# A change to a kernel

A Trainium2 kernel in Tile for eight cores. Each change is traced through the code before it is run; then its result is given, and at the end why.

## The reference

~~~python
import numpy as np
import jax
import jax.numpy as jnp
def _softmax(x, axis=-1):
    return jax.nn.softmax(x, axis=axis)
def _gelu(x):
    return jax.nn.gelu(x, approximate=True)
def _silu(x):
    return jax.nn.silu(x)
def _sigmoid(x):
    return jax.nn.sigmoid(x)
def _layernorm(x, axis=-1, eps=1e-05):
    m = jnp.mean(x, axis=axis, keepdims=True)
    v = jnp.var(x, axis=axis, keepdims=True)
    return (x - m) / jnp.sqrt(v + eps)
def _scatter_add(tgt, idx, src, axis=0):
    return tgt.at[idx].add(src)
def _segment_sum(src, seg, n):
    return jax.ops.segment_sum(src, seg, n)
kernel_name = 'mk_seq_postln_d1_jaxref_r8_450cb3'
def setup_float32(seed: int=0):
    np.random.seed(seed)
    _w = jnp.asarray
    def _L0_attn_setup():
        import jax, jax.numpy as jnp
        import numpy as np
        import math
        EMBED_DIM = 128
        NUM_HEADS = 16
        HEAD_DIM = EMBED_DIM // NUM_HEADS
        key = jax.random.key(0)
        ks = jax.random.split(key, 5)
        B, S, D = (2, 256, EMBED_DIM)
        s = 1.0 / math.sqrt(D)
        x = jax.random.normal(ks[0], (B, S, D), dtype=jnp.float32)
        W_qkv = jax.random.normal(ks[1], (3 * D, D), dtype=jnp.float32) * s
        b_qkv = jax.random.normal(ks[2], (3 * D,), dtype=jnp.float32) * 0.01
        W_out = jax.random.normal(ks[3], (D, D), dtype=jnp.float32) * s
        b_out = jax.random.normal(ks[4], (D,), dtype=jnp.float32) * 0.01
        return {'x': x, 'W_qkv': W_qkv, 'b_qkv': b_qkv, 'W_out': W_out, 'b_out': b_out}
    _L0_attn_in = _L0_attn_setup()
    def _L0_ffn_setup():
        import jax, jax.numpy as jnp
        import numpy as np
        TOP_K = 8
        key = jax.random.key(0)
        ks = jax.random.split(key, 6)
        B, S, D, F, E = (2, 128, 128, 64, 64)
        x = jax.random.normal(ks[0], (B, S, D), dtype=jnp.float32)
        centroids = jax.random.normal(ks[1], (E, D), dtype=jnp.float32) * 0.05
        expert_biases = jnp.zeros((E,), dtype=jnp.float32)
        Ws_up = jax.random.normal(ks[2], (D, F), dtype=jnp.float32) / np.sqrt(D)
        Ws_down = jax.random.normal(ks[3], (F, D), dtype=jnp.float32) / np.sqrt(F)
        W_up = jax.random.normal(ks[4], (E, D, F), dtype=jnp.float32) / np.sqrt(D)
        W_down = jax.random.normal(ks[5], (E, F, D), dtype=jnp.float32) / np.sqrt(F)
        return {'x': x, 'centroids': centroids, 'expert_biases': expert_biases, 'Ws_up': Ws_up, 'Ws_down': Ws_down, 'W_up': W_up, 'W_down': W_down}
    _L0_ffn_in = _L0_ffn_setup()
    _d = {'L0_attn_x': _L0_attn_in['x'], 'L0_attn_W_qkv': _L0_attn_in['W_qkv'], 'L0_attn_b_qkv': _L0_attn_in['b_qkv'], 'L0_attn_W_out': _L0_attn_in['W_out'], 'L0_attn_b_out': _L0_attn_in['b_out'], 'L0_ffn_centroids': _L0_ffn_in['centroids'], 'L0_ffn_expert_biases': _L0_ffn_in['expert_biases'], 'L0_ffn_Ws_up': _L0_ffn_in['Ws_up'], 'L0_ffn_Ws_down': _L0_ffn_in['Ws_down'], 'L0_ffn_W_up': _L0_ffn_in['W_up'], 'L0_ffn_W_down': _L0_ffn_in['W_down']}
    _x0 = _d['L0_attn_x']
    _d['L0_attn_x'] = jax.random.normal(jax.random.fold_in(jax.random.key(0), 1), (4, 1024, 128), dtype=_x0.dtype)
    del _x0
    return _d
def reference_float32(L0_attn_x, L0_attn_W_qkv, L0_attn_b_qkv, L0_attn_W_out, L0_attn_b_out, L0_ffn_centroids, L0_ffn_expert_biases, L0_ffn_Ws_up, L0_ffn_Ws_down, L0_ffn_W_up, L0_ffn_W_down):
    def _L0_attn_ref(x, W_qkv, b_qkv, W_out, b_out):
        import jax, jax.numpy as jnp
        import numpy as np
        import math
        EMBED_DIM = 128
        NUM_HEADS = 16
        HEAD_DIM = EMBED_DIM // NUM_HEADS
        B, S, D = x.shape
        H, Hd = (NUM_HEADS, HEAD_DIM)
        slopes = jnp.power(2.0, 8.0 * jnp.arange(0, -H, -1, dtype=jnp.float32) / H)
        qkv = x @ W_qkv.T + b_qkv
        qkv = qkv.reshape(B, S, 3, H, Hd).transpose(2, 0, 3, 1, 4)
        q, k, v = (qkv[0], qkv[1], qkv[2])
        scores = jnp.einsum('bhqd,bhkd->bhqk', q, k) / math.sqrt(Hd)
        pos = jnp.arange(S)
        rel = jnp.abs(pos[None, :] - pos[:, None]).astype(jnp.float32)
        bias = -slopes[:, None, None] * rel
        probs = jax.nn.softmax(scores + bias[None], axis=-1)
        out = jnp.einsum('bhqk,bhkd->bhqd', probs, v)
        out = out.transpose(0, 2, 1, 3).reshape(B, S, D)
        return out @ W_out.T + b_out
    def _L0_ffn_ref(x, centroids, expert_biases, Ws_up, Ws_down, W_up, W_down):
        import jax, jax.numpy as jnp
        import numpy as np
        TOP_K = 8
        B, S, D = x.shape
        E = centroids.shape[0]
        T = B * S
        xf = x.reshape(T, D)
        shared = jax.nn.silu(xf @ Ws_up) @ Ws_down
        aff = xf @ centroids.T
        biased = aff + expert_biases
        _, idx = jax.lax.top_k(biased, TOP_K)
        sel = jnp.take_along_axis(aff, idx, axis=1)
        w = jax.nn.sigmoid(sel)
        w = w / (jnp.sum(w, axis=-1, keepdims=True) + 1e-08)
        cw = jnp.zeros((T, E), dtype=x.dtype).at[jnp.arange(T)[:, None], idx].add(w)
        h = jax.nn.silu(jnp.einsum('td,edf->etf', xf, W_up))
        y = jnp.einsum('etf,efd->etd', h, W_down)
        routed = jnp.einsum('etd,te->td', y, cw)
        return (shared + routed).reshape(B, S, D)
    x = L0_attn_x
    x = _layernorm(x + _L0_attn_ref(x, L0_attn_W_qkv, L0_attn_b_qkv, L0_attn_W_out, L0_attn_b_out), axis=-1)
    x = _layernorm(x + _L0_ffn_ref(x, L0_ffn_centroids, L0_ffn_expert_biases, L0_ffn_Ws_up, L0_ffn_Ws_down, L0_ffn_W_up, L0_ffn_W_down), axis=-1)
    return x
_drawn_inputs = setup_float32
def setup_float32(seed=0):
    import zlib
    import numpy as np
    out = dict(_drawn_inputs(seed))
    spreads = {'L0_ffn_expert_biases': (0.0, 0.1)}
    factors = {}
    for name, (base, spread) in spreads.items():
        noise = np.random.default_rng([zlib.crc32(name.encode()), seed]).standard_normal(out[name].shape)
        drawn = base * np.exp(spread * noise) if base else spread * noise
        out[name] = jnp.asarray(drawn.astype(out[name].dtype))
    for name, factor in factors.items():
        out[name] = (out[name] * factor).astype(out[name].dtype)
    return out
def setup_inputs():
    return {k: jnp.asarray(v).astype(jnp.bfloat16) for k, v in setup_float32(0).items()}
def reference(**inputs):
    out = reference_float32(**{k: v.astype(jnp.float32) for k, v in inputs.items()})
    return jax.tree.map(lambda v: v.astype(jnp.bfloat16), out)
~~~

## The kernel

This version passes the check below. Parts that the changes do not touch are left out, as marked.

~~~python
from collections import deque
from itertools import chain
import numpy as np
import ml_dtypes
import concourse.bass as bass
import concourse.tile as tile
from concourse import mybir
from concourse.masks import make_identity
BF = mybir.dt.bfloat16
F32 = mybir.dt.float32
ACTF = mybir.ActivationFunctionType
ALU = mybir.AluOpType
AX = mybir.AxisListType
ET = mybir.EngineType
S = 1024
H = 16
E = 64
NQ = 512
GROUPS = [(0, 256), (256, 128), (384, 128)]
NA = 384
MOE_ORDER = {ET.PE, ET.Activation, ET.DVE}
KD = 9
KF = 32
RT8 = float(np.sqrt(8.0))
SHIFT = 40.0
SMAX = 96.0
RDEN_HI = float(np.exp(8.0 + SHIFT))
DEN_HI = float(np.exp(80.0))
DIST = [(SMAX + 8.0 + 24.0) * 2.0 ** (0.5 * h) for h in range(H)]
NB = 6
TORD = (3, 2, 1, 0)
def input_shard_spec():
    return {"L0_attn_x": (("core_a", "core_b"), None, None)}
def _bf(a):
    return np.asarray(a, dtype=np.float32).astype(ml_dtypes.bfloat16)
# ... lines 36 to 85 left out
    units, cur, used = [], [], 0
# ... lines 87 to 99 left out
def kernel(tc, ins, outs):
# ... lines 101 to 110 left out
    slope_d = nc.inline_tensor(
        np.concatenate([np.tile(slopes[None, :], (128, 1)), ((rows >= 0) & (rows < KD)).astype(np.float32)], axis=1), name="slope_tab"
# ... lines 113 to 116 left out
    cw_d = [nc.dram_tensor(f"cw_scratch{g}", [2, 32, n], BF) for g, (_, n) in enumerate(GROUPS[:-1])]
# ... lines 118 to 123 left out
    ):
        def st(shape, dt, name):
            return cst.tile(shape, dt, name=name)
# ... lines 127 to 129 left out
        idb = st([128, 128], BF, "idb")
# ... lines 131 to 139 left out
        ebias = st([128, E], BF, "ebias")
        wsu = st([128, 64], BF, "wsu")
        wsd = st([64, 128], BF, "wsd")
        wu = st([128, E, 64], BF, "wu")
        wd = st([128, 32, 128], BF, "wd")
# ... lines 145 to 181 left out
        attT2 = st([128, 1, 128], BF, "attT2")
# ... lines 183 to 194 left out
        pf = st([128, 128], F32, "pf")
        cvec = st([128, 3, 4], F32, "cvec")
        xT = st([128, S], BF, "xT")
        qT = st([128, 2, 4, NQ], BF, "qT")
        kT = st([128, 4, S], BF, "kT")
        wvo = st([128, 2, 128], BF, "wvo")
        x1 = st([128, 4, 128], F32, "x1")
        x1T = st([128, NQ], F32, "x1T")
        x1b = st([128, NQ], BF, "x1b")
        cwT = st([64, NQ], BF, "cwT")
        res = st([128, 4, 128], BF, "res")
        sel = st([64, E, 64], BF, "sel")
        cenT = st([128, 64], F32, "cenT")
        biasb = st([128, 128], F32, "biasb")
        cwb = [st([128, 32, n], BF, f"cwb{g}") for g, (_, n) in enumerate(GROUPS[:-1])]
        at = [st([128, n // 128, H, 8], BF, f"at{g}") for g, (_, n) in enumerate(GROUPS)]
        osb_all = st([128, 4, NQ], F32, "osb")
        osb = [osb_all[:, :, c0:c0 + n] for c0, n in GROUPS]
        def s_tile(name):
            return psS.tile([128, 2, 512], F32, name=name, tag="S")
        sus = []
        for g, (c0, n) in enumerate(GROUPS):
# ... lines 217 to 224 left out
        for i, (g, t, us, _, _) in enumerate(sus):
            for hh in range(2):
                if us[hh] is not None:
                    lastu[(g, t, hh)] = i
        def scores(i):
            g, t, us, _, _ = sus[i]
            tiles = []
            work = [[], []]
            for hh in range(2):
                if us[hh] is None:
                    tiles.append(None)
                    continue
                sp = s_tile("sp")
                tiles.append(sp)
                for kb, a, b, kind, off in us[hh][0]:
                    for e in range(2):
                        work[hh].append((sp[:, e, off:off + b - a], 32 * (2 * hh + e), kb, a, b, kind))
            for j in range(0, max(len(w) for w in work), 2):
                for hh in range(2):
                    for o, r0, kb, a, b, kind in work[hh][j:j + 2]:
                        kk = KD if kind == "d" else KF
                        nc.tensor.matmul(
                            o, lhsT=kT[r0:r0 + kk, t, kb * 128:(kb + 1) * 128],
                            rhs=qT[r0:r0 + kk, 1 if kind == "m" else 0, t, a:b],
                            start=True, stop=True,
                        )
            return tiles
        def exps(i, tiles):
            g, t, us, _, _ = sus[i]
            ps = []
            for hh in range(2):
                if us[hh] is None:
                    ps.append(None)
                    continue
                unit, used = us[hh]
                p = wk.tile([128, 2, 512], BF, name="p", tag="p", bufs=8)
                nc.scalar.activation(p[:, :, 0:used], tiles[hh][:, :, 0:used], ACTF.Exp, scale=float(1.0 / RT8))
                ps.append(p)
            return ps
        def masks(i, ps):
            g, t, us, _, _ = sus[i]
            for hh in range(2):
                if us[hh] is None:
                    continue
                hp = 4 * t + 2 * hh
                p = ps[hh]
                for kb, a, b, kind, off in us[hh][0]:
                    if kind == "d":
                        m0 = a - 128 * kb
                        nc.vector.tensor_mul(
                            p[:, :, off:off + b - a], p[:, :, off:off + b - a], mask[:, hp:hp + 2, m0:m0 + b - a]
                        )
        def exact_attention():
            dist = wk.tile([128, 1920], F32, name="dist", tag="dist", bufs=1)
            nc.sync.dma_start(out=dist[:], in_=dist_d[:, :])
            slope = wk.tile([128, H + 4], F32, name="slope", tag="slope", bufs=1)
            nc.sync.dma_start(out=slope[:], in_=slope_d[:, :])
            osx = wk.tile([32, H, 128], F32, name="osx", tag="osx", bufs=1)
            with tc.For_i(0, 4) as jj:
                with tc.For_i(0, 4) as t, tc.For_i(0, 4) as gi:
                    qm = wk.tile([128, 128], BF, name="xqm", tag="xqm", bufs=1)
# ... lines 286 to 289 left out
                    vt = wk.tile([128, 8, 32], BF, name="xvt", tag="xvt", bufs=1)
# ... lines 291 to 297 left out
                    sb = wk.tile([128, 2, 512], F32, name="xsb", tag="xsb", bufs=1)
# ... lines 299 to 302 left out
                    mx = wk.tile([128, 1], F32, name="xmx", tag="xmx")
                    nc.vector.tensor_reduce(mx[:], sb[:].rearrange("p a n -> p (a n)"), axis=AX.X, op=ALU.max)
                    nc.vector.tensor_scalar(mx[:], mx[:], -1.0 / RT8, None, op0=ALU.mult)
                    p = wk.tile([128, 2, 512], BF, name="p", tag="p", bufs=8)
                    nc.scalar.activation(p[:], sb[:], ACTF.Exp, bias=mx[:], scale=1.0 / RT8)
                    tp = psS.tile([128, 8, 128], BF, name="xtp", tag="S")
# ... lines 309 to 311 left out
                    p2 = wk.tile([128, 8, 128], BF, name="p", tag="p", bufs=8)
                    nc.vector.tensor_copy(p2[:], tp[:])
                    o = psO.tile([32, 128], F32, name="xo", tag="O")
# ... lines 315 to 319 left out
                for e in range(4):
                    nc.vector.tensor_copy(
                        osb_all[32 * e:32 * e + 32, :, bass.ds(jj * 128, 128)],
                        osx[:].rearrange("p (t g) q -> p t g q", g=4)[:, :, e, :],
                    )
            norm_t(0, 2, 4)
            for g in range(len(GROUPS) - 1):
                for _ in fill_post(g):
                    pass
            norm_t(2, 1, 4)
            for _ in pre_post(2):
                pass
        def norm_out(dn, j0, nt):
            stats = wk.tile([128, nt, 6], F32, name="stats2", tag="stats2")
            mv = wk.tile([128, nt, 2], F32, name="mv2", tag="mv2")
            for j in range(nt):
                nc.vector.bn_stats(stats[:, j, :], dn[:, j, :])
                nc.vector.bn_aggr(mv[:, j, :], stats[:, j, :])
            rstd = rstd_of(mv, nt)
            yield
            for j in range(nt):
                nc.vector.tensor_scalar(
                    res[:, j0 + j, :], dn[:, j, :], mv[:, j, 0:1], rstd[:, j:j + 1], op0=ALU.subtract, op1=ALU.mult
                )
        lastg = len(GROUPS) - 1
        mu = [(g, u) for g, (_, n) in enumerate(GROUPS) for u in range(n // 32)]
        dn_a = [None]
        dn_b = {}
        def shared(g0, c0, n, shs=None):
            sh = s_tile("sh")[0:64, 0, 0:n]
            nc.tensor.matmul(sh, lhsT=wsu[:], rhs=x1b[:, c0:c0 + n], start=True, stop=True)
            if shs is None:
                shs = wk.tile([64, n], BF, name=f"shs{g0}", tag=f"shs{g0}", bufs=1)
            nc.scalar.activation(shs[:], sh, ACTF.Silu)
            return shs
        def up(k, hs=None):
# ... lines 356 to 365 left out
            if hs is None:
                hs = wk.tile([128, npu, n], BF, name="hs", tag="hs", bufs=5)
# ... lines 368 to 383 left out
        def gate(k, hs, gs=None, bv=None):
            g, u = mu[k]
            c0, n = GROUPS[g]
            npu = 1024 // n
            if gs is None:
                gs = wk.tile([128, npu, n], BF, name="gs", tag="gs", bufs=4)
            if g < len(cwb):
                nc.vector.tensor_mul(gs[:], hs[:], cwb[g][:, u * npu:(u + 1) * npu, :])
            else:
                nc.vector.tensor_mul(gs[:], hs[:], bv)
            return gs
        def down(k, gs):
# ... lines 396 to 398 left out
            for i in range(npu):
                pr = u * npu + i
                if c0 < NA:
                    nc.tensor.matmul(
                        dn_a[0][:, c0:c0 + n], lhsT=wd[:, pr, :], rhs=gs[:, i, :], start=False, stop=(pr == 31),
                        skip_group_check=True,
                    )
                else:
                    nc.tensor.matmul(
                        dn_b[0][:, 0, :], lhsT=gs[:, i, :], rhs=wd[:, pr, :], start=False, stop=(pr == 31),
                        skip_group_check=True,
                    )
        oacc = {}
        def pvs(i, ps):
            g, t, us, fst, lst = sus[i]
            c0, n = GROUPS[g]
            if fst:
                oacc["turn"] ^= 1
# ... lines 417 to 446 left out
        with tc.manual_schedule(engines={ET.PE, ET.Activation, ET.DVE}):
            nc.scalar.activation(warm[:], warm[:], ACTF.Exp)
            wu0 = s_tile("wu0")
            def warm_up(k):
                for _ in range(k):
                    nc.tensor.matmul(wu0[:, 0, :], lhsT=zero[:, 0:128], rhs=zero[:], start=True, stop=True)
            warm_up(6)
            wT = psM.tile([128, 3, 128], BF, name="wT", tag="M")
# ... lines 455 to 463 left out
            for half in range(2):
# ... lines 465 to 474 left out
                if half == 0:
# ... lines 476 to 485 left out
                    k0 = psM.tile([128, 512], F32, name="k0", tag="M")
                    q0 = psO.tile([128, 512], F32, name="q0", tag="O")
# ... lines 488 to 495 left out
            def evac_k(t, ps, c0, a, b):
                nc.vector.scalar_tensor_tensor(
                    kT[:, t, c0 + a:c0 + b], ps[:, a:b], cvec[:, 0, t:t + 1], tabs[:, c0 + a:c0 + b], op0=ALU.add, op1=ALU.add
                )
            def proj_k(t, c0, ps):
                nc.tensor.matmul(ps, lhsT=wpad[:, 1, t, :], rhs=xT[:, c0:c0 + 512], start=True, stop=True)
                evac_k(t, ps, c0, 0, 512)
            def evac_q(t, ps, w, a, b):
                nc.vector.scalar_tensor_tensor(
                    qT[:, w, t, a:b], ps[:, a:b], cvec[:, 1 + w, t:t + 1], tabs[:, S + a:S + b],
                    op0=ALU.add, op1=ALU.add if w == 0 else ALU.subtract,
                )
            def evac_v(half, ps):
                nc.vector.tensor_copy(
                    vaug[:, half * 4:half * 4 + 4, :, 0:8], ps.rearrange("p (b h m) -> p b h m", b=4, m=8)
                )
            def proj_v(half, ps, late=False):
                for j in range(4):
                    kb = half * 4 + j
                    nc.tensor.matmul(
                        ps[:, j * 128:(j + 1) * 128], lhsT=xT[:, kb * 128:(kb + 1) * 128], rhs=wvo[:, 0, :], start=True, stop=True
                    )
                if not late:
                    evac_v(half, ps)
# ... lines 520 to 524 left out
            m1 = psM.tile([128, 512], F32, name="m1", tag="M")
# ... lines 526 to 529 left out
            def fill_setup():
                def k_step(t, c0):
                    ps = psM.tile([128, 512], F32, name="f", tag="M")
                    nc.tensor.matmul(ps[:], lhsT=wpad[:, 1, t, :], rhs=xT[:, c0:c0 + 512], start=True, stop=True)
                    yield
                    evac_k(t, ps[:], c0, 0, 512)
                    yield
                def q_step(t):
                    ps = psM.tile([128, 512], F32, name="f", tag="M")
                    nc.tensor.matmul(ps[:], lhsT=wpad[:, 0, t, :], rhs=xT[:, 0:512], start=True, stop=True)
                    yield
                    for w in range(2):
                        evac_q(t, ps[:], w, 0, 512)
                    yield
                def v_step():
                    ps = psM.tile([128, 512], F32, name="f", tag="M")
                    proj_v(1, ps[:], True)
                    yield
                    evac_v(1, ps[:])
                    yield
# ... lines 550 to 562 left out
                ps = psM.tile([128, 256], BF, name="f", tag="M")
# ... lines 564 to 568 left out
                bvr = wk.tile([128, 128], BF, name="bvr", tag="bvr")
                nc.vector.tensor_copy(bvr[:], bvc[:].broadcast_to([128, 128]))
                yield
                ps = psM.tile([128, 128], F32, name="f", tag="M")
# ... lines 573 to 577 left out
            def guard():
                onesb = tabs[:, S + NQ:].rearrange("p (t h) -> p t h", t=2)
                top = wk.tile([NB, 4], F32, name="gtop", tag="gtop")
                for i, sq in enumerate((sqq, sqk[:, :, 0:512], sqk[:, :, 512:1024])):
                    ps = psM.tile([NB, 512], F32, name="f", tag="M")
# ... lines 583 to 592 left out
                ps = psM.tile([1, 1], F32, name="f", tag="M")
# ... lines 594 to 597 left out
            def check():
                ps = s_tile("f")[0:1, 0, 0:128]
                nc.tensor.matmul(ps, lhsT=onef[:], rhs=dens[:].rearrange("p w j h o -> p (w j h o)"), start=True, stop=True)
                yield
                junk = wk.tile([1, 128], F32, name="junk", tag="junk", bufs=1)
                nc.vector.scalar_tensor_tensor(
                    junk[:], ps, 1.0, lim[:], op0=ALU.mult, op1=ALU.is_le, accum_out=flagi[:]
                )
            def norm_g(g, ta, tb, check_it=False):
                nt = GROUPS[g][1] // 128
                m = tb - ta
                ot = psM.tile([128, nt, m, 128], F32, name="ot", tag="M")
                for t in range(ta, tb):
                    for j in range(nt):
                        nc.tensor.transpose(ot[:, j, t - ta, :], osb[g][:, t, j * 128:(j + 1) * 128], idf[:])
                yield
                ov = ot[:].rearrange("p j t (g m) -> p j (t g) m", m=32)
                j0 = GROUPS[g][0] // 128
                rden = dens[:, 1, j0:j0 + nt, 4 * ta:4 * tb, :]
                nc.vector.reciprocal(rden, ov[:, :, :, 8:9])
                nc.vector.tensor_copy(dens[:, 0, j0:j0 + nt, 4 * ta:4 * tb, :], ov[:, :, :, 8:9])
                chk = check() if check_it else iter(())
                next(chk, None)
                nc.vector.tensor_mul(
                    at[g][:, :, 4 * ta:4 * tb, :], ov[:, :, :, 0:8], rden.broadcast_to([128, nt, 4 * m, 8])
                )
                next(chk, None)
            def norm_t(*a):
                for _ in norm_g(*a):
                    pass
            def norm_step(g, t):
                yield from norm_g(g, t, 4)
                yield
            def pre_post(g):
                nt = GROUPS[g][1] // 128
                yield from norm_g(g, 0, {0: 2, 1: 4, 2: 1}[g], g == 2)
                yield
                aT = psM.tile([128, nt, 128], BF, name="aT", tag="M")
                for j in range(nt):
                    nc.tensor.transpose(aT[:, j, :], at[g][:, j].rearrange("p h m -> p (h m)"), idb[:])
                yield
                attT = attT2 if g == 2 else wk.tile([128, nt, 128], BF, name="attT", tag="attT")
                nc.vector.tensor_copy(attT[:], aT[:])
                return attT
            def fill_post(g):
                c0, n = GROUPS[g]
                nt = n // 128
                j0 = c0 // 128
                if g == 2:
                    attT = attT2
                else:
                    attT = yield from pre_post(g)
                    yield
                z = psM.tile([128, nt, 128], F32, name="z", tag="M")
                for j in range(nt):
                    jj = j0 + j
                    nc.tensor.matmul(z[:, j, :], lhsT=xT[:, 128 * jj:128 * jj + 128], rhs=idb[:], start=True, stop=False)
                    nc.tensor.matmul(z[:, j, :], lhsT=attT[:, j, :], rhs=wvo[:, 1, :], start=False, stop=True)
                yield
                zsb = wk.tile([128, nt, 128], F32, name="zsb", tag="zsb")
                nc.vector.tensor_add(zsb[:], z[:], biasb[:].unsqueeze(1).broadcast_to([128, nt, 128]))
                stats = wk.tile([128, nt, 6], F32, name="stats", tag="stats")
                mv = wk.tile([128, nt, 2], F32, name="mv", tag="mv")
# ... lines 661 to 674 left out
                xt = psM.tile([128, nt, 128], F32, name="xt", tag="M")
# ... lines 676 to 681 left out
                af = psM.tile([128, nt, E], F32, name="af", tag="M")
# ... lines 683 to 687 left out
                sg = wk.tile([128, nt, E], F32, name="sg", tag="sg")
                nc.scalar.activation(sg[:], af[:], ACTF.Tanh, scale=0.5)
                bi = wk.tile([128, nt, E], F32, name="bi", tag="bi")
                nc.vector.tensor_add(bi[:], af[:], ebias[:].unsqueeze(1).broadcast_to([128, nt, E]))
                top = wk.tile([128, nt, 8], F32, name="top", tag="top")
                rep = wk.tile([128, nt, E], F32, name="rep", tag="rep")
# ... lines 694 to 698 left out
                msk = wk.tile([128, nt, E], F32, name="msk", tag="msk")
# ... lines 700 to 702 left out
                w2 = wk.tile([128, nt, E], F32, name="w2", tag="w2")
                nc.vector.tensor_scalar(sg[:], sg[:], 0.5, 0.5, op0=ALU.mult, op1=ALU.add)
                nc.vector.tensor_mul(w2[:], sg[:], msk[:])
                sm = wk.tile([128, nt, 1], F32, name="sm", tag="sm")
# ... lines 707 to 709 left out
                cw = wk.tile([128, nt, E], BF, name="cw", tag="cw")
# ... lines 711 to 715 left out
                cT = psM.tile([64, nt, 128], BF, name="cT", tag="M")
                for j in range(nt):
                    nc.tensor.transpose(cT[:, j, :], cw[:, j, :], idb[:])
                yield
                nc.vector.tensor_copy(cwT[:, c0:c0 + n], cT[:].rearrange("p j q -> p (j q)"))
                if g == 0:
                    spread(g)
                yield
            def spread(g):
                    c0, n = GROUPS[g]
                    nc.sync.dma_start(out=cw_d[g][:, :, :].rearrange("two i n -> i two n"), in_=cwT[:, c0:c0 + n])
                    for e2 in range(2):
                        nc.sync.dma_start(
                            out=cwb[g][64 * e2:64 * e2 + 64].rearrange("p i n -> p (i n)"),
                            in_=cw_d[g][e2].rearrange("i n -> (i n)").unsqueeze(0).partition_broadcast(64),
                        )
            def rstd_of(mv, nt):
                vpe = wk.tile([128, nt], F32, name="vpe", tag="vpe")
                nc.vector.tensor_scalar(vpe[:], mv[:, :, 1], 1e-5, None, op0=ALU.add)
                rstd = wk.tile([128, nt], F32, name="rstd", tag="rstd")
                nc.gpsimd.tensor_tensor(rstd[:], vpe[:], nhalf[:, 0:nt], op=ALU.pow)
                return rstd
            fills = deque([fill_setup(), guard()])
            def fill_step():
                while fills:
                    try:
                        next(fills[0])
                        return True
                    except StopIteration:
                        fills.popleft()
                return False
            def add_fill(gen):
                fills.append(gen)
            pend = deque()
            def retire():
                i, ps = pend.popleft()
                pvs(i, ps)
                g, t, _, _, lst = sus[i]
                if lst and (g, t) == (0, 2):
                    return norm_step(g, t)
                if lst and t == TORD[-1] and g < 2:
                    return fill_post(g)
                return iter(())
            oacc["bank"] = psO.tile([128, 2, 256], F32, name="o", tag="O")
            oacc["turn"] = 0
            oacc[0] = oacc["bank"][:, 1, :]
            def keep_busy(cols):
                while cols > 0:
                    n = oacc[0].shape[1]
                    nc.tensor.matmul(
                        oacc[0], lhsT=zero[:, 0:128], rhs=xT[:, 0:n], start="live" not in oacc, stop=True, skip_group_check=True
                    )
                    cols -= n
            for i in range(len(sus)):
                used = [u[1] for u in sus[i][2] if u is not None]
                span = sum(0.05 + u / 600.0 for u in used)
                light = i >= 13
                ps = exps(i, tiles)
                if len(pend) == 2:
                    add_fill(retire())
                if i == 0:
                    tiles = scores(1)
                keep_busy(1050.0 * span - sum(used) + (512 if light else 0) - (512 if 1 < i < 13 else 0))
                fill_step()
                fill_step()
                if 0 < i < len(sus) - 1:
                    tiles = scores(i + 1)
                if light:
                    fill_step()
                    fill_step()
                masks(i, ps)
                pend.append((i, ps))
            retire()
            add_fill(norm_step(2, 1))
            fill_step()
            keep_busy(512)
            fill_step()
            retire()
            fill_step()
            keep_busy(256)
            fill_step()
            ahead = [up(0)]
# ... lines 798 to 806 left out
        with tc.If(safe < 128, preferred_fallthrough_block=False):
            exact_attention()
            for k in range(2):
                up(k, ahead[k])
                gate(k, ahead[k], gated[k])
            shared("a", 0, NA, shs)
        with tc.manual_schedule(engines=MOE_ORDER):
            spread(1)
            def fill_out(g):
                c0, n = GROUPS[g]
                ds = wk.tile([128, n], F32, name="dsa", tag="dsa", bufs=2)
                nc.vector.tensor_add(ds[:], dn_a[0][:, c0:c0 + n], x1T[:, c0:c0 + n])
                yield
                dt = s_tile("dta")[:, 0, 0:n].rearrange("p (j d) -> p j d", d=128)
                for j in range(n // 128):
                    nc.tensor.transpose(dt[:, j, :], ds[:, j * 128:(j + 1) * 128], idf[:])
                yield from norm_out(dt, c0 // 128, n // 128)
                send(g)
                yield
            def open_b(shs):
                dn = psM.tile([128, 1, 128], F32, name="dnb", tag="M")
                nc.tensor.matmul(dn[:, 0, :], lhsT=pf[:], rhs=x1[:, NA // 128, :], start=True, stop=False, skip_group_check=True)
                nc.tensor.matmul(dn[:, 0, :], lhsT=shs[:], rhs=wsd[:], start=False, stop=False, skip_group_check=True)
                dn_b[0] = dn
            def post_b():
                c0, n = GROUPS[2]
                j = c0 // 128
                z = psM.tile([128, 1, 128], F32, name="z", tag="M")
                nc.tensor.matmul(z[:, 0, :], lhsT=xT[:, 128 * j:128 * j + 128], rhs=idb[:], start=True, stop=False)
                nc.tensor.matmul(z[:, 0, :], lhsT=attT2[:, 0, :], rhs=wvo[:, 1, :], start=False, stop=True)
                zsb = wk.tile([128, 128], F32, name="zsb", tag="zsb")
                nc.vector.tensor_add(zsb[:], z[:, 0, :], biasb[:])
                stats = wk.tile([128, 6], F32, name="stats", tag="stats")
                mv = wk.tile([128, 1, 2], F32, name="mv", tag="mv")
                nc.vector.bn_stats(stats[:], zsb[:])
                nc.vector.bn_aggr(mv[:, 0, :], stats[:])
                rstd = rstd_of(mv, 1)
                yield
                nc.vector.tensor_scalar(
                    x1[:, j, :], zsb[:], mv[:, 0, 0:1], rstd[:, 0:1], op0=ALU.subtract, op1=ALU.mult
                )
                yield
                xt = psM.tile([128, 128], F32, name="xt", tag="M")
                nc.tensor.transpose(xt[:], x1[:, j, :], pf[:])
                yield
                nc.vector.tensor_copy(x1T[:, c0:c0 + n], xt[:])
                nc.scalar.copy(x1b[:, c0:c0 + n], xt[:])
                yield
                af = psM.tile([128, E], F32, name="af", tag="M")
                nc.tensor.matmul(af[:], lhsT=x1T[:, c0:c0 + n], rhs=cenT[:], start=True, stop=True)
                yield
                bi = wk.tile([128, E], F32, name="bi", tag="bi")
                nc.vector.tensor_add(bi[:], af[:], ebias[:])
                sg = wk.tile([128, E], F32, name="sg", tag="sg")
                nc.scalar.activation(sg[:], af[:], ACTF.Tanh, scale=0.5)
                top = wk.tile([128, 8], F32, name="top", tag="top")
                rep = wk.tile([128, E], F32, name="rep", tag="rep")
                nc.vector.max(top[:], bi[:])
                nc.vector.match_replace(out=rep[:], in_to_replace=top[:], in_values=bi[:], imm_value=-3.0e38)
                msk = wk.tile([128, E], F32, name="msk", tag="msk")
                nc.vector.tensor_tensor(msk[:], rep[:], bi[:], op=ALU.not_equal)
                yield
                nc.vector.tensor_scalar(sg[:], sg[:], 0.5, 0.5, op0=ALU.mult, op1=ALU.add)
                w2 = wk.tile([128, E], F32, name="w2", tag="w2")
                sm = wk.tile([128, 1], F32, name="sm", tag="sm")
                nc.vector.scalar_tensor_tensor(
                    w2[:], sg[:], 1.0, msk[:], op0=ALU.mult, op1=ALU.mult, accum_out=sm[:]
                )
                nc.vector.tensor_scalar(sm[:], sm[:], 1e-8, None, op0=ALU.add)
                nc.vector.reciprocal(sm[:], sm[:])
                cw = wk.tile([128, E], BF, name="cw", tag="cw")
                nc.vector.tensor_scalar(cw[:], w2[:], sm[:, 0:1], None, op0=ALU.mult)
                yield
                cT = psM.tile([64, 128], BF, name="cT", tag="M")
                nc.tensor.transpose(cT[:], cw[:], idb[:])
                yield
                nc.vector.tensor_copy(cwT[:, c0:c0 + n], cT[:])
                yield
            def moe():
                hs = deque()
                gs = dict(enumerate(gated))
                outs_ = deque()
                nu = len(mu)
                left = [n // 32 for _, n in GROUPS]
                post = post_b()
                def fill_out_b():
                    yield from norm_out(dn_b[0], NA // 128, 1)
                    send(lastg)
                    yield
                def u():
                    k = nu - left_up[0]
                    if k < nu:
                        hs.append(up(k))
                        left_up[0] -= 1
                def g(bv=None):
                    k = len(gs)
                    gs[k] = gate(k, hs.popleft(), bv=bv)
                def d(k):
                    down(k, gs[k])
                    gr = mu[k][0]
                    left[gr] -= 1
                    if left[gr] == 0:
                        outs_.append(fill_out_b() if gr == lastg else fill_out(gr))
                def p():
                    next(post, None)
                def o():
                    for it in list(outs_):
                        if next(it, 0) == 0:
                            outs_.remove(it)
                left_up = [nu - 2]
                p()
                u()
                u()
                dn_a[0] = psO.tile([128, NA], F32, name="dna", tag="O")
# ... lines 921 to 955 left out
            o4 = out.rearrange("(b) (hf j p) d -> p b hf j d", hf=2, p=128)
            def send(k):
                ev, (c0, n) = every[k], GROUPS[k]
                cc.remote_dma_broadcast_einops(
                    ev[:], res[:].rearrange("p j d -> p (j d)")[:, c0:c0 + n],
                    remote_sem=cc.sems[k], repeat="R p f -> S p R f",
                )
            def store(cc, k):
                ev, (c0, n) = every[k], GROUPS[k]
                cc.wait_inc(cc.sems[k], 16, acquire=[ev[:]])
                for j in range(n // 128):
                    jj = c0 // 128 + j
                    for hf in range(2):
                        dj = jj if hf == 0 else 3 - jj
                        src = ev[:, :, j * 128:(j + 1) * 128].rearrange("p (b hf) d -> p b hf d", hf=2)
                        (nc.sync if hf == 0 else nc.scalar).dma_start(out=o4[:, :, hf, dj, :], in_=src[:, :, hf, :])
# ... lines 972 to 977 left out
~~~

## The check

Each version is built for the chip and then run in the instruction-level simulator with its race detector on. The run must end, and the outputs must be finite and agree with the reference within bounds. A version can fail by a data race, a semaphore race, a deadlock, NaN or inf, wrong values, a read of memory that it has not written, or a refusal by the build. The simulator fills memory that was never written with NaN and refuses most reads of bytes that still belong to an earlier tile. Tile gives a tile its slot at its first write; tiles of one tag take their slots in the order in which the code first writes them, while other ready work may be reordered; a deadlock over slots is found when the kernel is built.

## Change 1, to the kernel above

~~~diff
--- before.py
+++ after.py
@@ -17,7 +17,7 @@
 E = 64
 NQ = 512
 GROUPS = [(0, 256), (256, 128), (384, 128)]
-NA = 384
+NA = 256
 MOE_ORDER = {ET.PE, ET.Activation, ET.DVE}
 KD = 9
 KF = 32
@@ -179,7 +179,7 @@
         nc.gpsimd.memset(nhalf[:], -0.5)
         onev = st([128, 1], BF, "onev")
         nc.gpsimd.memset(onev[:], 1.0)
-        attT2 = st([128, 1, 128], BF, "attT2")
+        attT2 = st([128, 2, 128], BF, "attT2")
         okn = st([NB, 1], BF, "okn")
         dens = st([128, 2, 4, H, 1], F32, "dens")
         lim = st([1, 128], F32, "lim")
@@ -323,9 +323,9 @@
                         osx[:].rearrange("p (t g) q -> p t g q", g=4)[:, :, e, :],
                     )
             norm_t(0, 2, 4)
-            for g in range(len(GROUPS) - 1):
-                for _ in fill_post(g):
-                    pass
+            for _ in fill_post(0):
+                pass
+            norm_t(1, 0, 4)
             norm_t(2, 1, 4)
             for _ in pre_post(2):
                 pass
@@ -342,7 +342,7 @@
                     res[:, j0 + j, :], dn[:, j, :], mv[:, j, 0:1], rstd[:, j:j + 1], op0=ALU.subtract, op1=ALU.mult
                 )
         lastg = len(GROUPS) - 1
-        mu = [(g, u) for g, (_, n) in enumerate(GROUPS) for u in range(n // 32)]
+        mu = [(g, u) for g in (0, 2, 1) for u in range(GROUPS[g][1] // 32)]
         dn_a = [None]
         dn_b = {}
         def shared(g0, c0, n, shs=None):
@@ -405,7 +405,7 @@
                     )
                 else:
                     nc.tensor.matmul(
-                        dn_b[0][:, 0, :], lhsT=gs[:, i, :], rhs=wd[:, pr, :], start=False, stop=(pr == 31),
+                        dn_b[0][:, g - 1, :], lhsT=gs[:, i, :], rhs=wd[:, pr, :], start=False, stop=(pr == 31),
                         skip_group_check=True,
                     )
         oacc = {}
@@ -629,25 +629,22 @@
                 yield from norm_g(g, t, 4)
                 yield
             def pre_post(g):
-                nt = GROUPS[g][1] // 128
-                yield from norm_g(g, 0, {0: 2, 1: 4, 2: 1}[g], g == 2)
-                yield
-                aT = psM.tile([128, nt, 128], BF, name="aT", tag="M")
-                for j in range(nt):
-                    nc.tensor.transpose(aT[:, j, :], at[g][:, j].rearrange("p h m -> p (h m)"), idb[:])
-                yield
-                attT = attT2 if g == 2 else wk.tile([128, nt, 128], BF, name="attT", tag="attT")
+                yield from norm_g(g, 0, 2 if g == 0 else 1, g == 2)
+                yield
+                aT = psM.tile([128, 2, 128], BF, name="aT", tag="M")
+                for j in range(2):
+                    src = at[0][:, j] if g == 0 else at[1 + j][:, 0]
+                    nc.tensor.transpose(aT[:, j, :], src.rearrange("p h m -> p (h m)"), idb[:])
+                yield
+                attT = attT2 if g == 2 else wk.tile([128, 2, 128], BF, name="attT", tag="attT")
                 nc.vector.tensor_copy(attT[:], aT[:])
                 return attT
             def fill_post(g):
                 c0, n = GROUPS[g]
                 nt = n // 128
                 j0 = c0 // 128
-                if g == 2:
-                    attT = attT2
-                else:
-                    attT = yield from pre_post(g)
-                    yield
+                attT = yield from pre_post(g)
+                yield
                 z = psM.tile([128, nt, 128], F32, name="z", tag="M")
                 for j in range(nt):
                     jj = j0 + j
@@ -718,8 +715,7 @@
                     nc.tensor.transpose(cT[:, j, :], cw[:, j, :], idb[:])
                 yield
                 nc.vector.tensor_copy(cwT[:, c0:c0 + n], cT[:].rearrange("p j q -> p (j q)"))
-                if g == 0:
-                    spread(g)
+                spread(g)
                 yield
             def spread(g):
                     c0, n = GROUPS[g]
@@ -753,8 +749,10 @@
                 g, t, _, _, lst = sus[i]
                 if lst and (g, t) == (0, 2):
                     return norm_step(g, t)
-                if lst and t == TORD[-1] and g < 2:
+                if lst and (g, t) == (0, TORD[-1]):
                     return fill_post(g)
+                if lst and (g, t) in ((1, TORD[-1]), (2, 1)):
+                    return norm_step(g, t)
                 return iter(())
             oacc["bank"] = psO.tile([128, 2, 256], F32, name="o", tag="O")
             oacc["turn"] = 0
@@ -775,18 +773,14 @@
                     add_fill(retire())
                 if i == 0:
                     tiles = scores(1)
-                keep_busy(1050.0 * span - sum(used) + (512 if light else 0) - (512 if 1 < i < 13 else 0))
+                keep_busy(1050.0 * span - sum(used) - (512 if 1 < i < 13 else 200))
                 fill_step()
                 fill_step()
                 if 0 < i < len(sus) - 1:
                     tiles = scores(i + 1)
-                if light:
-                    fill_step()
-                    fill_step()
                 masks(i, ps)
                 pend.append((i, ps))
             retire()
-            add_fill(norm_step(2, 1))
             fill_step()
             keep_busy(512)
             fill_step()
@@ -811,7 +805,6 @@
                 gate(k, ahead[k], gated[k])
             shared("a", 0, NA, shs)
         with tc.manual_schedule(engines=MOE_ORDER):
-            spread(1)
             def fill_out(g):
                 c0, n = GROUPS[g]
                 ds = wk.tile([128, n], F32, name="dsa", tag="dsa", bufs=2)
@@ -824,63 +817,81 @@
                 send(g)
                 yield
             def open_b(shs):
-                dn = psM.tile([128, 1, 128], F32, name="dnb", tag="M")
-                nc.tensor.matmul(dn[:, 0, :], lhsT=pf[:], rhs=x1[:, NA // 128, :], start=True, stop=False, skip_group_check=True)
-                nc.tensor.matmul(dn[:, 0, :], lhsT=shs[:], rhs=wsd[:], start=False, stop=False, skip_group_check=True)
+                dn = psM.tile([128, 2, 128], F32, name="dnb", tag="M")
+                for j in range(2):
+                    nc.tensor.matmul(
+                        dn[:, j, :], lhsT=pf[:], rhs=x1[:, NA // 128 + j, :], start=True, stop=False, skip_group_check=True
+                    )
+                    nc.tensor.matmul(
+                        dn[:, j, :], lhsT=shs[:, 128 * j:128 * j + 128], rhs=wsd[:], start=False, stop=False, skip_group_check=True
+                    )
                 dn_b[0] = dn
             def post_b():
-                c0, n = GROUPS[2]
-                j = c0 // 128
-                z = psM.tile([128, 1, 128], F32, name="z", tag="M")
-                nc.tensor.matmul(z[:, 0, :], lhsT=xT[:, 128 * j:128 * j + 128], rhs=idb[:], start=True, stop=False)
-                nc.tensor.matmul(z[:, 0, :], lhsT=attT2[:, 0, :], rhs=wvo[:, 1, :], start=False, stop=True)
-                zsb = wk.tile([128, 128], F32, name="zsb", tag="zsb")
-                nc.vector.tensor_add(zsb[:], z[:, 0, :], biasb[:])
-                stats = wk.tile([128, 6], F32, name="stats", tag="stats")
-                mv = wk.tile([128, 1, 2], F32, name="mv", tag="mv")
-                nc.vector.bn_stats(stats[:], zsb[:])
-                nc.vector.bn_aggr(mv[:, 0, :], stats[:])
-                rstd = rstd_of(mv, 1)
-                yield
-                nc.vector.tensor_scalar(
-                    x1[:, j, :], zsb[:], mv[:, 0, 0:1], rstd[:, 0:1], op0=ALU.subtract, op1=ALU.mult
-                )
-                yield
-                xt = psM.tile([128, 128], F32, name="xt", tag="M")
-                nc.tensor.transpose(xt[:], x1[:, j, :], pf[:])
-                yield
-                nc.vector.tensor_copy(x1T[:, c0:c0 + n], xt[:])
-                nc.scalar.copy(x1b[:, c0:c0 + n], xt[:])
-                yield
-                af = psM.tile([128, E], F32, name="af", tag="M")
-                nc.tensor.matmul(af[:], lhsT=x1T[:, c0:c0 + n], rhs=cenT[:], start=True, stop=True)
-                yield
-                bi = wk.tile([128, E], F32, name="bi", tag="bi")
-                nc.vector.tensor_add(bi[:], af[:], ebias[:])
-                sg = wk.tile([128, E], F32, name="sg", tag="sg")
+                j0 = NA // 128
+                z = psM.tile([128, 2, 128], F32, name="z", tag="M")
+                for j in range(2):
+                    jj = j0 + j
+                    nc.tensor.matmul(z[:, j, :], lhsT=xT[:, 128 * jj:128 * jj + 128], rhs=idb[:], start=True, stop=False)
+                    nc.tensor.matmul(z[:, j, :], lhsT=attT2[:, j, :], rhs=wvo[:, 1, :], start=False, stop=True)
+                zsb = wk.tile([128, 2, 128], F32, name="zsb", tag="zsb")
+                nc.vector.tensor_add(zsb[:], z[:], biasb[:].unsqueeze(1).broadcast_to([128, 2, 128]))
+                stats = wk.tile([128, 2, 6], F32, name="stats", tag="stats")
+                mv = wk.tile([128, 2, 2], F32, name="mv", tag="mv")
+                for j in range(2):
+                    nc.vector.bn_stats(stats[:, j, :], zsb[:, j, :])
+                for j in range(2):
+                    nc.vector.bn_aggr(mv[:, j, :], stats[:, j, :])
+                rstd = rstd_of(mv, 2)
+                yield
+                for j in range(2):
+                    nc.vector.tensor_scalar(
+                        x1[:, j0 + j, :], zsb[:, j, :], mv[:, j, 0:1], rstd[:, j:j + 1], op0=ALU.subtract, op1=ALU.mult
+                    )
+                yield
+                xt = psM.tile([128, 2, 128], F32, name="xt", tag="M")
+                for j in range(2):
+                    nc.tensor.transpose(xt[:, j, :], x1[:, j0 + j, :], pf[:])
+                yield
+                nc.vector.tensor_copy(x1T[:, NA:NQ], xt[:].rearrange("p j q -> p (j q)"))
+                nc.scalar.copy(x1b[:, NA:NQ], xt[:].rearrange("p j q -> p (j q)"))
+                yield
+                af = psM.tile([128, 2, E], F32, name="af", tag="M")
+                for j in range(2):
+                    nc.tensor.matmul(
+                        af[:, j, :], lhsT=x1T[:, NA + 128 * j:NA + 128 * j + 128], rhs=cenT[:], start=True, stop=True
+                    )
+                yield
+                bi = wk.tile([128, 2, E], F32, name="bi", tag="bi")
+                nc.vector.tensor_add(bi[:], af[:], ebias[:].unsqueeze(1).broadcast_to([128, 2, E]))
+                sg = wk.tile([128, 2, E], F32, name="sg", tag="sg")
                 nc.scalar.activation(sg[:], af[:], ACTF.Tanh, scale=0.5)
-                top = wk.tile([128, 8], F32, name="top", tag="top")
-                rep = wk.tile([128, E], F32, name="rep", tag="rep")
-                nc.vector.max(top[:], bi[:])
-                nc.vector.match_replace(out=rep[:], in_to_replace=top[:], in_values=bi[:], imm_value=-3.0e38)
-                msk = wk.tile([128, E], F32, name="msk", tag="msk")
+                top = wk.tile([128, 2, 8], F32, name="top", tag="top")
+                rep = wk.tile([128, 2, E], F32, name="rep", tag="rep")
+                for j in range(2):
+                    nc.vector.max(top[:, j, :], bi[:, j, :])
+                for j in range(2):
+                    nc.vector.match_replace(
+                        out=rep[:, j, :], in_to_replace=top[:, j, :], in_values=bi[:, j, :], imm_value=-3.0e38
+                    )
+                msk = wk.tile([128, 2, E], F32, name="msk", tag="msk")
                 nc.vector.tensor_tensor(msk[:], rep[:], bi[:], op=ALU.not_equal)
                 yield
                 nc.vector.tensor_scalar(sg[:], sg[:], 0.5, 0.5, op0=ALU.mult, op1=ALU.add)
-                w2 = wk.tile([128, E], F32, name="w2", tag="w2")
-                sm = wk.tile([128, 1], F32, name="sm", tag="sm")
-                nc.vector.scalar_tensor_tensor(
-                    w2[:], sg[:], 1.0, msk[:], op0=ALU.mult, op1=ALU.mult, accum_out=sm[:]
-                )
+                w2 = wk.tile([128, 2, E], F32, name="w2", tag="w2")
+                sm = wk.tile([128, 2, 1], F32, name="sm", tag="sm")
+                nc.vector.tensor_mul(w2[:], sg[:], msk[:])
+                nc.vector.tensor_reduce(sm[:], w2[:], axis=AX.X, op=ALU.add)
                 nc.vector.tensor_scalar(sm[:], sm[:], 1e-8, None, op0=ALU.add)
                 nc.vector.reciprocal(sm[:], sm[:])
-                cw = wk.tile([128, E], BF, name="cw", tag="cw")
-                nc.vector.tensor_scalar(cw[:], w2[:], sm[:, 0:1], None, op0=ALU.mult)
-                yield
-                cT = psM.tile([64, 128], BF, name="cT", tag="M")
-                nc.tensor.transpose(cT[:], cw[:], idb[:])
-                yield
-                nc.vector.tensor_copy(cwT[:, c0:c0 + n], cT[:])
+                cw = wk.tile([128, 2, E], BF, name="cw", tag="cw")
+                nc.vector.tensor_mul(cw[:], w2[:], sm[:].broadcast_to([128, 2, E]))
+                yield
+                cT = psM.tile([64, 2, 128], BF, name="cT", tag="M")
+                for j in range(2):
+                    nc.tensor.transpose(cT[:, j, :], cw[:, j, :], idb[:])
+                yield
+                nc.vector.tensor_copy(cwT[:, NA:NQ], cT[:].rearrange("p j q -> p (j q)"))
+                spread(1)
                 yield
             def moe():
                 hs = deque()
@@ -889,9 +900,9 @@
                 nu = len(mu)
                 left = [n // 32 for _, n in GROUPS]
                 post = post_b()
-                def fill_out_b():
-                    yield from norm_out(dn_b[0], NA // 128, 1)
-                    send(lastg)
+                def fill_out_b(g):
+                    yield from norm_out(dn_b[0][:, g - 1:g], GROUPS[g][0] // 128, 1)
+                    send(g)
                     yield
                 def u():
                     k = nu - left_up[0]
@@ -906,7 +917,7 @@
                     gr = mu[k][0]
                     left[gr] -= 1
                     if left[gr] == 0:
-                        outs_.append(fill_out_b() if gr == lastg else fill_out(gr))
+                        outs_.append(fill_out(gr) if gr == 0 else fill_out_b(gr))
                 def p():
                     next(post, None)
                 def o():
~~~

### Trace

1. Hunks in order.
   - `NA` 384 → 256: `dn_a` becomes [128, 256], and `shared("a", 0, NA, shs)` covers 256 columns.
   - `attT2` gets two blocks, 256 B more per partition.
   - `exact_attention`: only `fill_post(0)` runs, then `norm_t(1, 0, 4)`.
   - `mu` order is 0, 2, 1.
   - `down` writes `dn_b[0][:, g - 1, :]`.
   - `pre_post` always transposes two blocks. Argument 2 combines `at[1]` and `at[2]`.
   - `fill_post` loses its g == 2 branch, and `spread(g)` there is unconditional.
   - `retire` returns `norm_step` for (1, 0) and (2, 1). The tail `add_fill(norm_step(2, 1))`, the light fill steps and the early `spread(1)` go.
   - `open_b` and `post_b` handle two blocks. `post_b` ends with `spread(1)`.
   - `fill_out_b(g)` takes slice `g - 1`.

2. `mu`. `GROUPS[g][1] // 32` gives 8, 4, 4 units, so k = 0..7 is group 0, 8..11 is group 2 and 12..15 is group 1. `gate` uses `cwb[g]` for g = 0 and 1 and `bv` for g = 2. Does moe supply `bv` for k = 8..11? The moe lines that call `g(...)` and `spread_pe` are left out, so this cannot be settled here and no verdict rests on it.

3. `pre_post`. With argument 0 it reads `at[0][:, 0]` and `at[0][:, 1]`, and `at[0]` is [128, 2, 16, 8]. With argument 2 it reads `at[1][:, 0]` and `at[2][:, 0]`, each flattened to [128, 128]. The tile `aT` is 2 × 128 × 2 B = 512 B, inside one bank. The transposes accumulate nothing, so their start flags do no harm to each other.

4. Is every part of `at[1]` and `at[2]` written? For group 1, `norm_step(1, 0)` calls `norm_g(1, 0, 4)`, which covers t = 0..3. Its `ot` is 1 × 4 × 128 × 4 B = 2048 B, one bank. For group 2, `norm_step(2, 1)` covers t = 1..3 and `pre_post(2)` covers t = 0 through `norm_g(2, 0, 1, True)`. Together with group 0 (t 2..3 from `norm_step(0, 2)`, t 0..1 from `fill_post(0)`), all of `dens` that `check` reads has a writer.

5. Does the generator for (2, 1) reach `fills`? Only `add_fill(retire())` in the loop keeps a return value; the two tail `retire()` calls throw it away. The tail retires the last two entries of `sus`. If the last one of (2, 1) were the penultimate entry, its normalisation would be lost. `_units` is partly left out. From `DIST`, heads 2 and 3 at t = 0 reach 362 positions, so queries 384..511 meet roughly 106 + 5·128 + 106 = 852 columns, more than one 512-column unit. On that estimate (2, 0) has two entries, both fall in the tail, and (2, 1) is retired at the last loop trip, where its generator is kept. The printed lines leave this probable rather than proved.

6. The moved `spread(1)`. It reads `cwT[:, 256:384]`, and `post_b` now writes `cwT[:, NA:NQ]`, columns 256..511, immediately before it. `cwb[1]` is needed only from k = 12, the last units. The order of write, DRAM round trip and read goes through tiles and a DRAM tensor that Tile tracks, and the copy into `cwT` stands above the DMA in program order. `fill_post` is now used for g = 0 only, so its unconditional `spread(g)` means `spread(0)`.

7. `post_b` operands. `z`, `xt` and `af` are 1024, 1024 and 512 B, each within a bank. For `z`, block 0 gets start, then its closing matmul, before block 1 starts; no matmul returns to block 0 later, so a start in block 1 costs nothing. `sm` is [128, 2, 1], reduced over the innermost axis from `w2`, and broadcast to [128, 2, E]. The number of yields is nine before and nine after, so the hidden `p()` calls meet the same stages. PSUM is read by VectorE and ScalarE only, and each VectorE add has one PSUM input.

8. `open_b`. Here the accumulation does return to an earlier block. `dn = psM.tile([128, 2, 128], F32, ...)` is 1024 B per partition, and since a PSUM tile is padded to one bank, both blocks share one 2 KiB bank. The Tensor engine's matmuls land in issue order, as the Trainium skill's PSUM page states, and the code's order is:
   - j = 0, `lhsT=pf[:]`, `start=True`: all the bank's written bits are cleared, then those of columns 0..127 are set; data is x1 of tokens 256..383.
   - j = 0, `lhsT=shs[:, 0:128]`, `start=False`: the shared expert's output is added.
   - j = 1, `lhsT=pf[:]`, `start=True`: x1 of tokens 384..511 goes to columns 128..255.
   - j = 1, `lhsT=shs[:, 128:256]`, `start=False`: added.
   
   Does the third matmul disturb block 0? The same page says that a first-in-group matmul clears the bits, not the data, of the whole 2 KiB bank on every quadrant it writes, whichever bytes it names. M is 128, so all four quadrants are written. After it, columns 0..127 keep x1 + shared as data, but their bits are clear.

9. What reads those bits next? At k = 8..11, group 2, `down` writes `dn_b[0][:, 1, :]` with `start=False`; columns 128..255 have set bits, and the sums are right. At k = 12, group 1, u = 0, i = 0, pr = 0, it writes `dn_b[0][:, 0, :]`, `start=False`. The bits of columns 0..127 are clear, so this matmul overwrites x1 + shared with the first expert pair's product and sets the bits. The other 31 (pr = 1..31) add to it. `skip_group_check=True` stops no hardware behaviour.

10. Could another line restore the bits or the sum? No printed matmul without start touches columns 0..127 between the third matmul and k = 12, and VectorE or ScalarE writes do not change bits. Before the change `dn` was [128, 1, 128] with a single start, so its second and later matmuls all found their bits set. If hidden lines call `open_b` at any other point before the first group 2 or group 1 `down`, the result is the same, since both starts sit inside `open_b`.

11. Effect. `norm_out(dn_b[0][:, 0:1], 2, 1)` normalises the routed sum alone for tokens 256..383. The residual x1 (unit variance after the layernorm) and the shared expert are missing, so the output rows differ by order one, and remain finite. `send(1)` and `store` carry those rows to the output.

12. Remaining places. `fill_out(0)` uses `dn_a` columns 0..255 and `x1T`. `fill_out_b` writes `res[:, 2]` or `res[:, 3]` by `GROUPS[g][0] // 128` and sends its own group's semaphore. In `exact_attention`, `norm_t(1, 0, 4)` and `norm_t(2, 1, 4)` precede `pre_post(2)`, giving `attT2` both blocks.

13. Weighing. The loss of the written bits in `open_b` follows on every schedule that keeps the PE order, and no error is raised. The hidden `bv` supply (step 2) and the tail `retire()` (step 5) are possible earlier failures, not shown by printed lines. The forecast is finite wrong values in the 128 tokens of group 1.

Verdict before the run: it gives wrong values (chance of passing: 4 in 100).

### Result

The version gave wrong values.

~~~text
AssertionError: relative error 6.405688e-01 > 2e-2
assert 0.6405688138993875 < 0.02
~~~

## Trying a fix

Steps 8 to 11 found it. The relative error 6.405688e-01 against the bound 2e-2 fits one group of four token blocks losing x1 and the shared expert. In `open_b` only the j = 0 matmul with `pf` may carry `start=True`.

~~~diff
--- before.py
+++ after.py
@@ -821,5 +821,5 @@
                 for j in range(2):
                     nc.tensor.matmul(
-                        dn[:, j, :], lhsT=pf[:], rhs=x1[:, NA // 128 + j, :], start=True, stop=False, skip_group_check=True
+                        dn[:, j, :], lhsT=pf[:], rhs=x1[:, NA // 128 + j, :], start=(j == 0), stop=False, skip_group_check=True
                     )
                     nc.tensor.matmul(
~~~

The j = 0 start clears the whole bank's bits, so the j = 1 matmul without start finds columns 128..255 clear and overwrites them. Columns 0..127 keep their set bits, and every later `down` adds in both blocks. No tile, space or count changes. A second fault could still show: the supply of `bv` and the tail `retire()` rest on lines left out. The error's size fits one lost block, so a pass is likely. Chance of passing: 90 in 100.

The patched version was refused by the build.

~~~text
(TensorScalarPtr: I-1564)Source Kernel "test_kernel:timed_kernel"File "kernel.py",line 603 [INTERNAL_ERROR] [NCC_IXCG995] DveReadAccumulator output must be a floating-point type, but it is Dtype::int32 - Please open a support ticket at https:/issues/new. You may also be able to obtain more information using the 'XLA_IR_DEBUG' and 'XLA_HLO_DEBUG' environment variables.
~~~

### A second try, on top of the first

The unpatched version ran as far as the value comparison with the refused line in it, so the first fault is likely gone and the build now shows one that it hid. NCC_IXCG995 says that the accumulator read has an int32 output and must have a floating-point one. Counted through the version, line 603 is the `scalar_tensor_tensor` in `check`, whose `accum_out=flagi[:]` takes the sum of 128 `is_le` results. No line of change 1 touches it, and the patch did not either. The declaration of `flagi` is left out; it is likely int32 because `safe < 128` is tested on an integer. A repair can accumulate in F32 and convert afterwards. Doing so inside `check` keeps `flagi` as its readers expect. The other printed `accum_out`, on `sm`, was F32 and the change removed it.

~~~diff
--- before.py
+++ after.py
@@ -601,7 +601,9 @@
                 yield
                 junk = wk.tile([1, 128], F32, name="junk", tag="junk", bufs=1)
+                flagf = wk.tile([1, 1], F32, name="flagf", tag="flagf", bufs=1)
                 nc.vector.scalar_tensor_tensor(
-                    junk[:], ps, 1.0, lim[:], op0=ALU.mult, op1=ALU.is_le, accum_out=flagi[:]
+                    junk[:], ps, 1.0, lim[:], op0=ALU.mult, op1=ALU.is_le, accum_out=flagf[:]
                 )
+                nc.vector.tensor_copy(flagi[:], flagf[:])
             def norm_g(g, ta, tb, check_it=False):
                 nt = GROUPS[g][1] // 128
~~~

The accumulator now ends in an F32 tile, and `tensor_copy` turns a whole number from 0 to 128 into int32 exactly, so `safe < 128` decides as before. Tile orders the copy between the sum and the readers of `flagi`. The new tile takes one small padded slot, which could matter only if SBUF is nearly full. A left-out instruction with the same int32 output could still be refused, and the shape of `flagi` is taken from its use. Chance of passing: 77 in 100.

The patched version passed the check.

The run confirms that the bank's single start and the F32 accumulator together pass; the patched version was not run on a chip. The patch cures both faults and gives up nothing of the change, at the cost of one small tile and one copy. The shape of `flagi` was inferred from use. Why the build refused a line that the passing kernel also has is not shown. Nor is it shown that the first fault hid the refusal, as the second try has it: the check builds a version before it runs it, and the refusal by itself said nothing about whether the first fault was gone. Only the last run shows that.

## Why change 1 failed

The rule is that of the Trainium skill's PSUM page: a first-in-group matmul clears the written bits of its whole bank on the quadrants it writes, so two groups open there may have only one such matmul between them. A matmul that then finds clear bits overwrites, which is why block 1 needs no start. In the kernel above, `open_b` had one block and one start in its bank.

A chip would be harmed as well: the page reports this loss measured, with no error raised.

The refusal by the build has a rule too. The skill's page on the Vector engine's scalar operands and state across instructions states that the accumulator read fails a type check at compile time on int32 tensors. The sum therefore goes to an F32 tile and is converted by a copy, exactly for whole numbers up to 128.

The trace in hindsight. The forecast was right. Steps 8 and 9 decided it. The recounts hold: 1024 B for `dn`, nine yields in each `post_b`, and 32 expert pairs over k = 12..15.

Steps 2 and 5 rested on left-out lines, step 5 on an estimate of `_units`. The patched version keeps `mu`, the gating and the two bare tail `retire()` calls, so its pass settles both doubts in the simulator: `bv` is supplied for group 2, and the (2, 1) normalisation is not lost.

The trace did not look at the dtype of the accumulator output in `check`, a line outside the change, where the build stopped after the first try.

To carry over. When a PSUM accumulator grows from one block to several inside one bank, count the `start=True` matmuls per bank and quadrant: a later start clears the written bits of a block still open, and that block's next `start=False` matmul overwrites its sum.
